# A change to a kernel

A Trainium2 kernel in Tile for eight cores. Each change is traced through the code before it is run; then its result is given, and at the end why.

## The inputs

From the reference program:

~~~python
kernel_name = 'mk_xattn_ffn_d1_seqx_r4_1a51a3'
~~~

The reference program's inputs, by name, type and shape, before any split over the cores:

~~~text
x: bfloat16 [4, 512, 512]
ctx_2048: bfloat16 [4, 512, 512]
L0_xattn_Wh: bfloat16 [4, 128, 128]
L0_xattn_wg_w: bfloat16 [512, 512]
L0_xattn_wo_w: bfloat16 [512, 512]
L0_xattn_gn_gamma: bfloat16 [512]
L0_xattn_gn_beta: bfloat16 [512]
L0_ffn_Wg: bfloat16 [16, 512]
L0_ffn_W1: bfloat16 [16, 352, 512]
L0_ffn_W3: bfloat16 [16, 352, 512]
L0_ffn_W2: bfloat16 [16, 512, 352]
L0_ffn_Ws1: bfloat16 [704, 512]
L0_ffn_Ws3: bfloat16 [704, 512]
L0_ffn_Ws2: bfloat16 [512, 704]
~~~

## The kernel

This version passes the check below.

~~~python
import numpy as np
import ml_dtypes
from contextlib import ExitStack
import concourse.bass as bass
from concourse import mybir
from concourse.masks import make_identity
BF = mybir.dt.bfloat16
F32 = mybir.dt.float32
I32 = mybir.dt.int32
ALU = mybir.AluOpType
ACT = mybir.ActivationFunctionType
AX = mybir.AxisListType
ORDERED = {mybir.EngineType.PE, mybir.EngineType.DVE, mybir.EngineType.Activation}
GROUPS = [list(range(8))]
H, HD, S, D, NB = 4, 128, 512, 512, 4
CAP = 64
LN_EPS = 1e-5
GN_EPS = 1e-3
CH = (0, 128, 224)
SCH = (0, 128, 256, 384, 512, 576)
def input_shard_spec():
    e = ("core_a", "core_b", "hbm")
    return {
        "x": (None, e, None),
    }
def decay_table():
    gam = 1.0 - 2.0 ** (-5.0 - np.arange(H, dtype=np.float64))
    idx = np.arange(S, dtype=np.float64)
    expo = idx[None, :] - idx[:, None]
    dm = np.where(expo[None] <= 0, gam[:, None, None] ** np.minimum(expo, 0)[None], 0.0)
    dm = dm / np.sqrt(dm.sum(-1))[:, None, :] / np.sqrt(HD)
    t = dm.reshape(H, 8, 32, 2, 4, 128).transpose(1, 5, 0, 4, 3, 2)
    t = np.ascontiguousarray(t).reshape(8, 128, H * 4 * 64)
    odd = np.broadcast_to((np.arange(8) % 2)[:, None, None], (8, 128, 2)) ^ np.array([0, 1])
    return np.concatenate([t, odd], axis=2).astype(ml_dtypes.bfloat16)
def kernel(tc, ins, outs):
    with ExitStack() as es:
        es.enter_context(tc.manual_schedule(engines=ORDERED))
        body(tc, ins, outs[0], es)
def body(tc, ins, out, es):
    nc = tc.nc
    V, A, G, T, SP = nc.vector, nc.scalar, nc.gpsimd, nc.tensor, nc.sync
    mtab = nc.inline_tensor(decay_table(), name="decay_table")
    cp = es.enter_context(tc.sbuf_pool(name="const", bufs=1))
    bg = es.enter_context(tc.sbuf_pool(name="big", bufs=2))
    wk = es.enter_context(tc.sbuf_pool(name="work", bufs=2))
    pp = es.enter_context(tc.psum_pool(name="psum", bufs=7))
    att = ExitStack()
    ap = att.enter_context(tc.sbuf_pool(name="attn", bufs=1))
    pw = es.enter_context(tc.psum_pool(name="psumw", bufs=1))
    def ps(shape, dt=F32):
        return pp.tile(shape, dt, name="ps", tag="ps")
    A.preload_act_table_set("natural_log_exp_and_others")
    epst = cp.tile([128, 2], F32, name="epst")
    V.memset(epst[:, 0:1], LN_EPS)
    V.memset(epst[:, 1:2], GN_EPS)
    wz = cp.tile([128, 512], BF, name="wz")
    V.memset(wz[:], 0.0)
    wps = pw.tile([128, 512], F32, name="wps")
    def warm(n, cols=512):
        for _ in range(n):
            T.matmul(wps[:, 0:cols], lhsT=wz[:, 0:128], rhs=wz[:, 0:cols], start=True, stop=True)
    x_sb = ap.tile([128, 2, D], BF, name="x_sb")
    SP.dma_start(out=x_sb[:], in_=ins["x"][:].rearrange("b (s a) d -> (b s) a d", a=2))
    whT = ap.tile([128, H * HD], BF, name="whT")
    SP.dma_start_transpose(out=whT[:], in_=ins["L0_xattn_Wh"][:].rearrange("h d e -> (h d) e"))
    pid = SP.partition_id()
    gb = ap.tile([8, 128], BF, name="gb")
    SP.dma_start(out=gb[0:4, :], in_=ins["L0_xattn_gn_gamma"][:].rearrange("(k p) -> k p", p=128))
    SP.dma_start(out=gb[4:8, :], in_=ins["L0_xattn_gn_beta"][:].rearrange("(k p) -> k p", p=128))
    ctx = bg.tile([128, NB, 4, D], BF, name="ctx", tag="big")
    for b in range(NB):
        SP.dma_start(out=ctx[:, b], in_=ins["ctx_2048"][b].rearrange("(j p) d -> p j d", p=128))
    wg = ap.tile([128, 4, D], BF, name="wg")
    SP.dma_start(out=wg[:], in_=ins["L0_xattn_wg_w"][:].rearrange("(k p) n -> p k n", p=128))
    mtp = ap.tile([128, H * 4 * 64 + 2], BF, name="mtp")
    SP.dma_start(out=mtp[:], in_=mtab[bass.ds(pid, 1)].rearrange("a p f -> (a p) f"))
    mt = mtp[:, 0:H * 256].rearrange("p (h j s) -> p h j s", h=H, j=4)
    wo = ap.tile([128, 4, D], BF, name="wo")
    SP.dma_start(out=wo[:], in_=ins["L0_xattn_wo_w"][:].rearrange("(k p) n -> p k n", p=128))
    wgT = cp.tile([128, 4, 16], BF, name="wgT")
    SP.dma_start_transpose(out=wgT[:], in_=ins["L0_ffn_Wg"][:])
    ws1T = cp.tile([128, 4, 704], BF, name="ws1T")
    ws3T = cp.tile([128, 4, 704], BF, name="ws3T")
    ws2T = cp.tile([128, 6, D], BF, name="ws2T")
    SP.dma_start_transpose(out=ws1T[:], in_=ins["L0_ffn_Ws1"][:])
    SP.dma_start_transpose(out=ws3T[:], in_=ins["L0_ffn_Ws3"][:])
    SP.dma_start_transpose(out=ws2T[:, 0:5], in_=ins["L0_ffn_Ws2"][:, 0:640])
    SP.dma_start_transpose(out=ws2T[:, 5], in_=ins["L0_ffn_Ws2"][:, 576:704])
    w1T = cp.tile([128, 4, 704], BF, name="w1T")
    w3T = cp.tile([128, 4, 704], BF, name="w3T")
    w2T = cp.tile([128, 3, 2 * D], BF, name="w2T")
    for w, n in ((w1T, "L0_ffn_W1"), (w3T, "L0_ffn_W3")):
        SP.dma_start_transpose(out=w[:], in_=ins[n][bass.ds(pid * 2, 2)].rearrange("e i d -> (e i) d"))
    w2f = ins["L0_ffn_W2"][bass.ds(pid * 2, 2)].rearrange("e d i -> (e d) i")
    SP.dma_start_transpose(out=w2T[:, 0:2], in_=w2f[:, 0:256])
    SP.dma_start_transpose(out=w2T[:, 2], in_=w2f[:, 224:352])
    ident = cp.tile([128, 128], BF, name="ident")
    make_identity(nc, ident[:])
    less = ap.tile([128, 128], BF, name="less")
    G.memset(less[:], -1.0 / D)
    tri = cp.tile([128, 128], BF, name="tri")
    G.memset(tri[:], 1.0)
    G.affine_select(out=tri[:], in_=tri[:], compare_op=ALU.is_gt, fill=0.0, base=0,
                    pattern=[[1, 128]], channel_multiplier=-1)
    G.affine_select(out=tri[:], in_=tri[:], compare_op=ALU.not_equal, fill=-128.0, base=0,
                    pattern=[[1, 128]], channel_multiplier=-1)
    avg = cp.tile([128, 128], BF, name="avg")
    G.memset(avg[:], 1.0 / D)
    slot = cp.tile([128, CAP, 16], BF, name="slot")
    G.iota(slot[:], pattern=[[1, CAP], [0, 16]], base=-128, channel_multiplier=0, allow_small_or_imprecise_dtypes=True)
    gm8 = cp.tile([128, 2, 8], F32, name="gm8")
    V.memset(gm8[:], -1.0)
    def rstd_of(dst, var, eps):
        A.activation(dst, var, ACT.Ln, bias=epst[:, eps:eps + 1])
        A.activation(dst, dst, ACT.Exp, scale=-0.5)
    def moments(src):
        st = wk.tile([128, 6], F32, name="st")
        V.bn_stats(st[:], src)
        mv = wk.tile([128, 2], F32, name="mv")
        V.bn_aggr(mv[:], st[:])
        return mv
    def rstd(mv):
        rs = wk.tile([128, 1], F32, name="rs")
        rstd_of(rs[:], mv[:, 1:2], 0)
        return rs
    warm(9)
    xn = ap.tile([128, 2, D], BF, name="xn")
    mvs = [moments(x_sb[:, a]) for a in range(2)]
    rss = [rstd(mv) for mv in mvs]
    for a in range(2):
        V.tensor_scalar(xn[:, a], x_sb[:, a], mvs[a][:, 0:1], rss[a][:], ALU.subtract, ALU.mult)
    whd = lambda h: whT[:, h * 128:(h + 1) * 128]
    gm = ap.tile([128, H, 128], BF, name="gm")
    wbar = ap.tile([128, H, 128], BF, name="wbar")
    wc = ap.tile([128, H, 128], BF, name="wc")
    p = ps([128, H, 128])
    for h in range(H):
        T.matmul(p[:, h], lhsT=whd(h), rhs=whd(h), start=True, stop=True)
    A.copy(gm[:], p[:])
    xnT = ap.tile([128, 4, 256], BF, name="xnT")
    pt = ps([128, 4, 2, 128], BF)
    for a in range(2):
        for k in range(4):
            T.transpose(pt[:, k, a], xn[:, a, k * 128:(k + 1) * 128], ident[:])
    V.tensor_copy(xnT[:], pt[:].rearrange("p k a t -> p k (a t)"))
    p = ps([128, H, 128])
    p2 = ps([128, H, 128])
    for h in range(H):
        T.matmul(p[:, h], lhsT=whd(h), rhs=less[:], start=True, stop=True)
        T.matmul(p2[:, h], lhsT=whd(h), rhs=ident[:], start=True, stop=False)
        T.matmul(p2[:, h], lhsT=whd(h), rhs=less[:], start=False, stop=True)
    A.copy(wbar[:], p[:])
    A.copy(wc[:], p2[:])
    ctxT = bg.tile([128, NB, H, S], BF, name="ctxT", tag="big")
    def flip_ctx(b):
        for hh in range(2):
            p = ps([128, 2, 4, 128], BF)
            for h in range(2):
                for j in range(4):
                    c0 = (2 * hh + h) * 128
                    T.transpose(p[:, h, j], ctx[:, b, j, c0:c0 + 128], ident[:])
            dst = ctxT[:, b, 2 * hh:2 * hh + 2].rearrange("p h t -> p (h t)")
            src = p[:].rearrange("p h j t -> p (h j t)")
            if hh == 0:
                V.tensor_copy(dst, src)
            else:
                A.copy(dst, src)
    qT = ap.tile([128, H, 256], BF, name="qT")
    wT = ap.tile([128, 4, 256], BF, name="wT")
    wG = ap.tile([128, 4, 256], BF, name="wG")
    wB = ap.tile([128, 4, 256], BF, name="wB")
    gbT = cp.tile([128, 8], F32, name="gbT")
    def queries(hh):
        p = ps([128, 2, 256])
        for h in range(2):
            T.matmul(p[:, h], lhsT=gm[:, 2 * hh + h], rhs=xnT[:, 2 * hh + h], start=True, stop=True)
        A.copy(qT[:, 2 * hh:2 * hh + 2], p[:])
    def gate(kk):
        p = ps([128, 2, 256])
        for k2 in range(2):
            for k in range(4):
                c0 = (2 * kk + k2) * 128
                T.matmul(p[:, k2], lhsT=wg[:, k, c0:c0 + 128], rhs=xnT[:, k], start=k == 0, stop=k == 3)
        A.activation(wT[:, 2 * kk:2 * kk + 2], p[:], ACT.Relu)
    def gate_scale(k):
        V.tensor_scalar(wG[:, k], wT[:, k], gbT[:, k:k + 1], None, ALU.mult)
        V.tensor_scalar(wB[:, k], wT[:, k], gbT[:, 4 + k:5 + k], None, ALU.mult)
    at = ap.tile([128, H, 4, 64], BF, name="at")
    uT = ap.tile([128, H, 256], BF, name="uT")
    def scores(h):
        p = ps([128, 4, 64])
        for j in range(4):
            for b in range(NB):
                T.matmul(p[:, j], lhsT=ctxT[:, b, h, j * 128:(j + 1) * 128],
                         rhs=qT[:, h].rearrange("p (a t) -> p a t", a=2)[:, :, b * 32:(b + 1) * 32],
                         start=b == 0, stop=b == 3)
        tm = wk.tile([128, 4, 64], BF, name="tm")
        A.activation(tm[:], p[:], ACT.Abs)
        tb = wk.tile([128, 4, 64], BF, name="tb")
        V.tensor_tensor(tb[:], tm[:], mt[:, h], ALU.mult)
        V.tensor_scalar(at[:, h], tb[:], 1.0, None, ALU.max)
    def mix(h):
        p = ps([128, 2, 128])
        for b in range(NB):
            for j in range(4):
                T.matmul(p[:, :, b * 32:(b + 1) * 32], lhsT=ctx[:, b, j, h * 128:(h + 1) * 128], rhs=at[:, h, j],
                         start=j == 0, stop=j == 3)
        A.copy(uT[:, h], p[:].rearrange("p a t -> p (a t)"))
    def project(h, a):
        for g in range(H):
            T.matmul(po[a][:, g], lhsT=wc[:, h] if g == h else wbar[:, h], rhs=uT[:, h, a * 128:(a + 1) * 128],
                     start=h == 0 and g == 0, stop=h == 3 and g == 3, skip_group_check=True)
    def shift(a, ks):
        for k in ks:
            T.matmul(px[a][:], lhsT=wB[:, k, a * 128:(a + 1) * 128], rhs=wo[:, k], start=False, stop=False)
    pgb = ps([128, 8], BF)
    T.transpose(pgb[:], gb[:], ident[0:8, 0:8])
    V.tensor_copy(gbT[:], pgb[:])
    px = [ps([128, D]) for _ in range(2)]
    for a in range(2):
        T.matmul(px[a][:], lhsT=ident[:], rhs=x_sb[:, a], start=True, stop=False)
    flip_ctx(0)
    queries(0)
    queries(1)
    for b in range(1, NB):
        flip_ctx(b)
    for h in range(H):
        scores(h)
    gate(0)
    mix(0)
    mix(1)
    gate(1)
    po = [ps([128, H, 128]) for _ in range(2)]
    for a in range(2):
        project(0, a)
    mix(2)
    for k in range(4):
        gate_scale(k)
    for a in range(2):
        project(1, a)
    mix(3)
    for a in range(2):
        project(2, a)
    shift(0, range(4))
    project(3, 0)
    project(3, 1)
    t1 = ap.tile([128, 2, 4, 128], BF, name="t1")
    zT = ap.tile([128, 2, 4, 128], BF, name="zT")
    rv = ap.tile([128, 2, 128], F32, name="rv")
    rb = ap.tile([128, 2, 128], BF, name="rb")
    half = lambda t, a: t[:, :, a * 128:(a + 1) * 128]
    sq = []
    for a in range(2):
        s = wk.tile([128, H, 128], BF, name="sq")
        A.activation(s[:], po[a][:], ACT.Square)
        V.tensor_tensor(t1[:, a], po[a][:], half(wG, a), ALU.mult)
        sq.append(s)
    def variance(a):
        pv = ps([128, 128])
        for g in range(H):
            T.matmul(pv[:], lhsT=avg[:], rhs=sq[a][:, g], start=g == 0, stop=g == 3)
        A.activation(rv[:, a], pv[:], ACT.Ln, bias=epst[:, 1:2])
        A.activation(rb[:, a], rv[:, a], ACT.Exp, scale=-0.5)
        V.tensor_tensor(zT[:, a], t1[:, a], rb[:, a].unsqueeze(1).broadcast_to([128, 4, 128]), ALU.mult)
    def residual(a):
        for k in range(4):
            T.matmul(px[a][:], lhsT=zT[:, a, k], rhs=wo[:, k], start=False, stop=k == 3)
    shift(1, (0, 1))
    variance(0)
    shift(1, (2, 3))
    variance(1)
    residual(0)
    residual(1)
    oddf = cp.tile([128, 2], F32, name="oddf")
    G.tensor_copy(oddf[:], mtp[:, H * 256:H * 256 + 2])
    wgP = cp.tile([128, 4, 8, 2], BF, name="wgP")
    wgt = cp.tile([128, 4, 8, 2], BF, name="wgt")
    wg4 = wgT[:].rearrange("p k (s e) -> p k s e", e=2)
    G.tensor_scalar(wgt[:], wg4, oddf[:, 1:2], None, ALU.mult)
    for e in range(2):
        G.tensor_scalar(wgP[:, :, :, e], wg4[:, :, :, 1 - e], oddf[:, 0:1], None, ALU.mult)
    G.tensor_tensor(wgP[:], wgP[:], wgt[:], ALU.add)
    G.memset(ws2T[0:64, 5], 0.0)
    G.memset(w2T[0:32, 2], 0.0)
    att.close()
    fb = es.enter_context(tc.sbuf_pool(name="spill", bufs=1))
    xn2 = cp.tile([128, 2, D], BF, name="xn2")
    x1 = cp.tile([128, 2, D], F32, name="x1")
    xn2T = cp.tile([128, 4, 256], BF, name="xn2T")
    cw = cp.tile([128, 2, 16], BF, name="cw")
    f = cp.tile([128, 2, 16], BF, name="f")
    rk = cp.tile([128, 2, 16], BF, name="rk")
    rt = lambda n, w: wk.tile([128, w], F32, name=n)
    ex, mk, mx = ([rt(n + str(a), w) for a in range(2)] for n, w in (("ex", 16), ("mk", 16), ("mx", 1)))
    def flip_tokens(a, copy):
        p = ps([128, 4, 128], BF)
        for k in range(4):
            T.transpose(p[:, k], xn2[:, a, k * 128:(k + 1) * 128], ident[:])
        copy(half(xn2T, a), p[:])
    def logits(a):
        pl = ps([128, 16])
        for k in range(4):
            T.matmul(pl[:], lhsT=xn2T[:, k, a * 128:(a + 1) * 128], rhs=wgP[:, k].rearrange("p s e -> p (s e)"),
                     start=k == 0, stop=k == 3)
        return pl
    def top(a, pl):
        V.tensor_reduce(mx[a][:], pl[:], AX.X, ALU.max, negate=True)
        A.activation(ex[a][:], pl[:], ACT.Exp, bias=mx[a][:])
    def route(a):
        exg = ex[a][:].rearrange("p (g e) -> p g e", g=4)
        V.tensor_reduce(gm8[:, a, 0:4], exg, AX.X, ALU.max)
        g8 = rt("g8", 8)
        V.max(g8[:], gm8[:, a])
        V.scalar_tensor_tensor(mk[a][:].rearrange("p (g e) -> p g e", g=4),
                               gm8[:, a, 0:4].unsqueeze(2).broadcast_to([128, 4, 4]), g8[:, 1:2],
                               exg, ALU.is_ge, ALU.mult)
        m8 = rt("m8", 8)
        V.max(m8[:], mk[a][:])
        V.tensor_scalar(f[:, a], mk[a][:], m8[:, 3:4], None, ALU.is_ge)
    def weights(a):
        sm = rt("sm", 1)
        V.tensor_reduce(sm[:], ex[a][:], AX.X, ALU.add)
        rc = rt("rc", 1)
        V.reciprocal(rc[:], sm[:])
        V.scalar_tensor_tensor(cw[:, a], mk[a][:], rc[:], f[:, a], ALU.mult, ALU.mult)
    hs = cp.tile([128, 6, 256], BF, name="hs")
    acc = cp.tile([128, 2, D], F32, name="acc")
    def shared_up(a, i):
        p = ps([128, 2, 2, 128])
        for w, wt in enumerate((ws1T, ws3T)):
            for c in range(2):
                c0 = SCH[2 * i + c]
                for k in range(4):
                    T.matmul(p[:, w, c], lhsT=wt[:, k, c0:c0 + 128], rhs=half(xn2T, a)[:, k],
                             start=k == 0, stop=k == 3)
        return a, i, p
    def shared_act(a, i, p):
        sl = wk.tile([128, 2, 128], BF, name="sl")
        A.activation(sl[:], p[:, 0], ACT.Silu)
        V.tensor_tensor(half(hs, a)[:, 2 * i:2 * i + 2], sl[:], p[:, 1], ALU.mult)
    def shared_down(a):
        p = ps([128, D])
        for c in range(6):
            T.matmul(p[:], lhsT=hs[:, c, a * 128:(a + 1) * 128], rhs=ws2T[:, c], start=c == 0, stop=c == 5)
        V.tensor_tensor(acc[:, a], p[:], x1[:, a], ALU.add)
    over = cp.tile([128, 1], I32, name="over")
    def count_over():
        p = ps([128, 2, 16])
        T.matmul(p[:], lhsT=avg[:], rhs=f[:], start=True, stop=True)
        top = wk.tile([128, 1], F32, name="top")
        V.tensor_reduce(top[:], p[:], AX.XY, ALU.max)
        V.tensor_scalar(over[:], top[:], (CAP + 0.5) / D, None, ALU.is_gt)
    def serve_over():
        n = nc.values_load(over[0:1, 0:1], min_val=0, max_val=1)
        with tc.If(n > 0, preferred_fallthrough_block=False):
            wres = cp.tile([128, 2, 8, 2], F32, name="wres")
            V.scalar_tensor_tensor(wres[:].rearrange("p a s e -> p a (s e)"), rk[:], float(CAP - 128), cw[:],
                                   ALU.is_ge, ALU.mult)
            wex = cp.tile([128, 2, 8, 2], F32, name="wex")
            V.tensor_scalar(wex[:], wres[:], oddf[:, 1:2], None, ALU.mult)
            for e in range(2):
                V.scalar_tensor_tensor(wex[:, :, :, e], wres[:, :, :, 1 - e], oddf[:, 0:1], wex[:, :, :, e],
                                       ALU.mult, ALU.add)
            wcol = wex[:].rearrange("p a s e -> p a (s e)")
            with tc.For_i(0, 16, 1) as i:
                wT13 = []
                for n_, nm in (("L0_ffn_W1", "n1"), ("L0_ffn_W3", "n3")):
                    nat = fb.tile([128, 3, D], BF, name="nat", tag="nat")
                    for c in range(3):
                        SP.dma_start(out=nat[:, c], in_=ins[n_][bass.ds(i, 1), CH[c]:CH[c] + 128]
                                     .rearrange("e i d -> (e i) d"))
                    wt = fb.tile([128, 4, 384], BF, name="wt" + nm)
                    for c in range(3):
                        p = ps([128, 4, 128], BF)
                        for k in range(4):
                            T.transpose(p[:, k], nat[:, c, k * 128:(k + 1) * 128], ident[:])
                        V.tensor_copy(wt[:, :, c * 128:(c + 1) * 128], p[:])
                    wT13.append(wt)
                nat2 = fb.tile([128, 4, 352], BF, name="nat2")
                SP.dma_start(out=nat2[:], in_=ins["L0_ffn_W2"][bass.ds(i, 1)]
                             .rearrange("e (k p) i -> p (e k) i", p=128))
                wt2 = fb.tile([128, 3, D], BF, name="wt2")
                for c in range(3):
                    p = ps([128, 4, 128], BF)
                    for k in range(4):
                        T.transpose(p[:, k], nat2[:, k, CH[c]:CH[c] + 128], ident[:])
                    V.tensor_copy(wt2[:, c], p[:].rearrange("p k d -> p (k d)"))
                G.memset(wt2[0:32, 2], 0.0)
                ho = fb.tile([128, 3, 256], BF, name="ho")
                for c in range(3):
                    p = ps([128, 2, 256])
                    for w in range(2):
                        for k in range(4):
                            T.matmul(p[:, w], lhsT=wT13[w][:, k, c * 128:(c + 1) * 128], rhs=xn2T[:, k],
                                     start=k == 0, stop=k == 3)
                    so = fb.tile([128, 256], BF, name="so")
                    A.activation(so[:], p[:, 0], ACT.Silu)
                    V.tensor_tensor(ho[:, c], so[:], p[:, 1], ALU.mult)
                for a in range(2):
                    p = ps([128, D])
                    for c in range(3):
                        T.matmul(p[:], lhsT=ho[:, c, a * 128:(a + 1) * 128], rhs=wt2[:, c],
                                 start=c == 0, stop=c == 2)
                    V.scalar_tensor_tensor(x1[:, a], p[:], wcol[:, a, bass.ds(i, 1)], x1[:, a],
                                           ALU.mult, ALU.add)
    sel = [cp.tile([128, CAP, 16], BF, name=f"sel{i}") for i in range(2)]
    xs = [cp.tile([128, 8, 4, 128], BF, name=f"xs{i}") for i in range(2)]
    xr = [cp.tile([128, 8, 4, 128], BF, name=f"xr{i}") for i in range(2)]
    def rank(a):
        pr = ps([128, 16])
        T.matmul(pr[:], lhsT=tri[:], rhs=f[:, a], start=True, stop=True)
        V.tensor_copy(rk[:, a], pr[:])
    def select(a):
        V.tensor_tensor(sel[a][:], slot[:], rk[:, a].unsqueeze(1).broadcast_to([128, CAP, 16]), ALU.is_equal)
    def by_slot(t):
        return t[:].rearrange("p c (s e) -> p s e c", e=2)
    def pack(a, k):
        for g in range(2):
            p = ps([128, 4, 128])
            T.matmul(p[:].rearrange("p s (e c) -> p s e c", e=2), lhsT=xn2[:, a, k * 128:(k + 1) * 128],
                     rhs=by_slot(sel[a])[:, 4 * g:4 * g + 4], start=True, stop=True)
            if g == 0 or k == 3:
                A.copy(xs[a][:, 4 * g:4 * g + 4, k], p[:])
            else:
                V.tensor_copy(xs[a][:, 4:8, k], p[:])
    def dispatch(a):
        with tc.collective(replica_groups=GROUPS, shared_outs=[xr[a][:]], sems=1, stream=f"xr{a}") as cc:
            (recv,) = cc.sems
            inc = cc.remote_dma_broadcast_einops(
                xr[a][:].rearrange("p r k c -> p r (k c)"), xs[a][:].rearrange("p s k c -> p s (k c)"),
                remote_sem=recv, rearrange="R p S f -> S p R f")
            cc.wait_inc(recv, inc, acquire=[xr[a][:]])
    ret = [cp.tile([128, 8, 128], BF, name=f"ret{i}") for i in range(2)]
    def weigh(a):
        sw = wk.tile([128, CAP, 16], BF, name="sw")
        V.tensor_tensor(sw[:], sel[a][:], cw[:, a].unsqueeze(1).broadcast_to([128, CAP, 16]), ALU.mult)
        sw2 = wk.tile([128, 8, 2, CAP], BF, name="sw2")
        G.tensor_copy(sw2[:], by_slot(sw))
        return sw2
    def weigh_flip(a, sw2):
        p = ps([128, 8, 128], BF)
        for r in range(8):
            T.transpose(p[:, r], sw2[:, r].rearrange("p e c -> p (e c)"), ident[:])
        V.tensor_copy(ret[a][:], p[:])
    def picked(a, e, k):
        base = xr[a][:, 0, k]
        lead = tuple(base.ap[0])
        if e == 0:
            return bass.AP(base.tensor, base.offset, [lead, (1024, 4), (512 + CAP, 2), (1, CAP)])
        return bass.AP(base.tensor, base.offset + 512, [lead, (1024, 4), (CAP - 512, 2), (1, CAP)])
    def up(a, e):
        hT = wk.tile([128, 3, 512], BF, name="hT", bufs=3)
        for c in range(3):
            pa = []
            for w in (w1T, w3T):
                p = ps([128, 512])
                for k in range(4):
                    c0 = e * 352 + CH[c]
                    T.matmul(p[:].rearrange("p (j q c) -> p j q c", q=2, c=CAP), lhsT=w[:, k, c0:c0 + 128],
                             rhs=picked(a, e, k), start=k == 0, stop=k == 3)
                pa.append(p)
            sl = wk.tile([128, 512], BF, name="sle")
            A.activation(sl[:], pa[0][:], ACT.Silu)
            V.tensor_tensor(hT[:, c], sl[:], pa[1][:], ALU.mult)
        return hT
    ys = [cp.tile([128, 1, 8, D], BF, name="ys0"), cp.tile([128, 2, 8, D // 2], BF, name="ys1")]
    def down(a, e, hT, cb=0):
        n = ys[a].shape[3]
        for j in range(4):
            p = ps([128, n])
            for c in range(3):
                T.matmul(p[:], lhsT=hT[:, c, j * 128:(j + 1) * 128],
                         rhs=w2T[:, c, e * D + cb * n:e * D + (cb + 1) * n], start=c == 0, stop=c == 2)
            A.copy(ys[a][0:64, cb, 2 * j + e], p[0:64])
            V.tensor_copy(ys[a][64:128, cb, 2 * j + 1 - e], p[64:128])
    rcv = bg.tile([128, 2, 8 * D], BF, name="rcv", tag="big")
    fa = bg.tile([128, 2, 8 * D], BF, name="fa", tag="big")
    fin = [cp.tile([128, D], BF, name=f"fin{i}") for i in range(2)]
    def block(t, a, cb):
        n = ys[a].shape[3]
        return t[:, a, cb * 8 * n:(cb + 1) * 8 * n].rearrange("p (r f) -> p r f", r=8)
    def to_owner(a, cb=0):
        dst = block(rcv, a, cb)
        with tc.collective(replica_groups=GROUPS, shared_outs=[dst], sems=1, stream=f"rcv{a}{cb}") as cc:
            (recv,) = cc.sems
            inc = cc.remote_dma_broadcast_einops(dst, ys[a][:, cb], remote_sem=recv, rearrange="R p S f -> S p R f")
            cc.wait_inc(recv, inc, acquire=[dst])
    def finish(a, cb=0):
        n = ys[a].shape[3]
        src, dst, cols = block(rcv, a, cb), block(fa, a, cb), slice(cb * n, (cb + 1) * n)
        p = ps([128, n])
        for r in range(8):
            T.matmul(p[:], lhsT=ret[a][:, r], rhs=src[:, r], start=r == 0, stop=r == 7)
        V.tensor_tensor(fin[a][:, cols], p[:], acc[:, a, cols], ALU.add)
        with tc.collective(replica_groups=GROUPS, shared_outs=[dst], sems=1, stream=f"fa{a}{cb}") as cc:
            (recv,) = cc.sems
            inc = cc.remote_dma_broadcast_einops(dst, fin[a][:, cols], remote_sem=recv, repeat="R p f -> S p R f")
            cc.wait_inc(recv, inc, acquire=[dst])
    def store(a, cb=0):
        n = ys[a].shape[3]
        src = block(fa, a, cb)
        return [(SP if b % 2 == 0 else A).dma_start(
            out=out[b].rearrange("(r s a) d -> a s r d", a=2, s=32)[a][:, :, cb * n:(cb + 1) * n],
            in_=src[b * 32:(b + 1) * 32]) for b in range(NB)]
    def normalise(a, mv, rs):
        nb = rt("nb", 1)
        V.scalar_tensor_tensor(nb[:], mv[:, 0:1], -1.0, rs[:], ALU.mult, ALU.mult)
        A.activation(xn2[:, a], px[a][:], ACT.Identity, bias=nb[:], scale=rs[:])
    mv = moments(px[0][:])
    normalise(0, mv, rstd(mv))
    mv = moments(px[1][:])
    rs = rstd(mv)
    warm(4)
    flip_tokens(0, V.tensor_copy)
    normalise(1, mv, rs)
    warm(2)
    pl = logits(0)
    top(0, pl)
    flip_tokens(1, A.copy)
    A.copy(x1[:, 0], px[0][:])
    u = [shared_up(0, 0)]
    route(0)
    pl = logits(1)
    u.append(shared_up(0, 1))
    rank(0)
    top(1, pl)
    select(0)
    A.copy(x1[:, 1], px[1][:])
    route(1)
    u.append(shared_up(0, 2))
    for k in range(4):
        pack(0, k)
    dispatch(0)
    rank(1)
    select(1)
    count_over()
    for i in range(3):
        shared_act(*u[i])
    for a in range(2):
        weights(a)
    u = [shared_up(1, i) for i in range(2)]
    for k in range(4):
        pack(1, k)
    dispatch(1)
    u.append(shared_up(1, 2))
    for i in range(3):
        shared_act(*u[i])
    serve_over()
    sw = [weigh(a) for a in range(2)]
    h0 = up(0, 0)
    h1 = up(0, 1)
    weigh_flip(0, sw[0])
    down(0, 0, h0)
    down(0, 1, h1)
    to_owner(0)
    shared_down(0)
    weigh_flip(1, sw[1])
    h0 = up(1, 0)
    finish(0)
    h1 = up(1, 1)
    store(0)
    down(1, 0, h0, 0)
    down(1, 1, h1, 0)
    to_owner(1, 0)
    down(1, 0, h0, 1)
    down(1, 1, h1, 1)
    to_owner(1, 1)
    shared_down(1)
    warm(4)
    finish(1, 0)
    finish(1, 1)
    store(1, 0)
    store(1, 1)
~~~

## The check

Each version is built for the chip and then run in the instruction-level simulator with its race detector on. The run must end, and the outputs must be finite and agree with the reference within bounds. A version can fail by a data race, a semaphore race, a deadlock, NaN or inf, wrong values, a read of memory that it has not written, or a refusal by the build. The simulator fills memory that was never written with NaN and refuses most reads of bytes that still belong to an earlier tile. Tile gives a tile its slot at its first write; tiles of one tag take their slots in the order in which the code first writes them, while other ready work may be reordered; a deadlock over slots is found when the kernel is built.

## Change 1, to the kernel above

~~~diff
--- before.py
+++ after.py
@@ -56,10 +56,12 @@
     V.memset(epst[:, 1:2], GN_EPS)
     wz = cp.tile([128, 512], BF, name="wz")
     V.memset(wz[:], 0.0)
-    wps = pw.tile([128, 512], F32, name="wps")
-    def warm(n, cols=512):
+    def ps1(shape, dt=F32):
+        return pw.tile(shape, dt, name="ps1", tag="ps1")
+    def warm(n):
+        p = ps1([128, 512])
         for _ in range(n):
-            T.matmul(wps[:, 0:cols], lhsT=wz[:, 0:128], rhs=wz[:, 0:cols], start=True, stop=True)
+            T.matmul(p[:], lhsT=wz[:, 0:128], rhs=wz[:], start=True, stop=True)
     x_sb = ap.tile([128, 2, D], BF, name="x_sb")
     SP.dma_start(out=x_sb[:], in_=ins["x"][:].rearrange("b (s a) d -> (b s) a d", a=2))
     whT = ap.tile([128, H * HD], BF, name="whT")
@@ -71,11 +73,11 @@
     ctx = bg.tile([128, NB, 4, D], BF, name="ctx", tag="big")
     for b in range(NB):
         SP.dma_start(out=ctx[:, b], in_=ins["ctx_2048"][b].rearrange("(j p) d -> p j d", p=128))
-    wg = ap.tile([128, 4, D], BF, name="wg")
-    SP.dma_start(out=wg[:], in_=ins["L0_xattn_wg_w"][:].rearrange("(k p) n -> p k n", p=128))
     mtp = ap.tile([128, H * 4 * 64 + 2], BF, name="mtp")
     SP.dma_start(out=mtp[:], in_=mtab[bass.ds(pid, 1)].rearrange("a p f -> (a p) f"))
     mt = mtp[:, 0:H * 256].rearrange("p (h j s) -> p h j s", h=H, j=4)
+    wg = ap.tile([128, 4, D], BF, name="wg")
+    SP.dma_start(out=wg[:], in_=ins["L0_xattn_wg_w"][:].rearrange("(k p) n -> p k n", p=128))
     wo = ap.tile([128, 4, D], BF, name="wo")
     SP.dma_start(out=wo[:], in_=ins["L0_xattn_wo_w"][:].rearrange("(k p) n -> p k n", p=128))
     wgT = cp.tile([128, 4, 16], BF, name="wgT")
@@ -162,7 +164,7 @@
                     T.transpose(p[:, h, j], ctx[:, b, j, c0:c0 + 128], ident[:])
             dst = ctxT[:, b, 2 * hh:2 * hh + 2].rearrange("p h t -> p (h t)")
             src = p[:].rearrange("p h j t -> p (h j t)")
-            if hh == 0:
+            if hh == 0 or b == NB - 1:
                 V.tensor_copy(dst, src)
             else:
                 A.copy(dst, src)
@@ -242,7 +244,6 @@
     mix(3)
     for a in range(2):
         project(2, a)
-    shift(0, range(4))
     project(3, 0)
     project(3, 1)
     t1 = ap.tile([128, 2, 4, 128], BF, name="t1")
@@ -266,11 +267,13 @@
     def residual(a):
         for k in range(4):
             T.matmul(px[a][:], lhsT=zT[:, a, k], rhs=wo[:, k], start=False, stop=k == 3)
+    shift(0, (0, 1))
+    variance(0)
+    shift(0, (2, 3))
+    variance(1)
     shift(1, (0, 1))
-    variance(0)
+    residual(0)
     shift(1, (2, 3))
-    variance(1)
-    residual(0)
     residual(1)
     oddf = cp.tile([128, 2], F32, name="oddf")
     G.tensor_copy(oddf[:], mtp[:, H * 256:H * 256 + 2])
@@ -372,7 +375,7 @@
                                      .rearrange("e i d -> (e i) d"))
                     wt = fb.tile([128, 4, 384], BF, name="wt" + nm)
                     for c in range(3):
-                        p = ps([128, 4, 128], BF)
+                        p = ps1([128, 4, 128], BF)
                         for k in range(4):
                             T.transpose(p[:, k], nat[:, c, k * 128:(k + 1) * 128], ident[:])
                         V.tensor_copy(wt[:, :, c * 128:(c + 1) * 128], p[:])
@@ -382,14 +385,14 @@
                              .rearrange("e (k p) i -> p (e k) i", p=128))
                 wt2 = fb.tile([128, 3, D], BF, name="wt2")
                 for c in range(3):
-                    p = ps([128, 4, 128], BF)
+                    p = ps1([128, 4, 128], BF)
                     for k in range(4):
                         T.transpose(p[:, k], nat2[:, k, CH[c]:CH[c] + 128], ident[:])
                     V.tensor_copy(wt2[:, c], p[:].rearrange("p k d -> p (k d)"))
                 G.memset(wt2[0:32, 2], 0.0)
                 ho = fb.tile([128, 3, 256], BF, name="ho")
                 for c in range(3):
-                    p = ps([128, 2, 256])
+                    p = ps1([128, 2, 256])
                     for w in range(2):
                         for k in range(4):
                             T.matmul(p[:, w], lhsT=wT13[w][:, k, c * 128:(c + 1) * 128], rhs=xn2T[:, k],
@@ -398,7 +401,7 @@
                     A.activation(so[:], p[:, 0], ACT.Silu)
                     V.tensor_tensor(ho[:, c], so[:], p[:, 1], ALU.mult)
                 for a in range(2):
-                    p = ps([128, D])
+                    p = ps1([128, D])
                     for c in range(3):
                         T.matmul(p[:], lhsT=ho[:, c, a * 128:(a + 1) * 128], rhs=wt2[:, c],
                                  start=c == 0, stop=c == 2)
@@ -507,6 +510,7 @@
         nb = rt("nb", 1)
         V.scalar_tensor_tensor(nb[:], mv[:, 0:1], -1.0, rs[:], ALU.mult, ALU.mult)
         A.activation(xn2[:, a], px[a][:], ACT.Identity, bias=nb[:], scale=rs[:])
+    scrap = cp.tile([128, 1], F32, name="scrap")
     mv = moments(px[0][:])
     normalise(0, mv, rstd(mv))
     mv = moments(px[1][:])
@@ -521,32 +525,31 @@
     A.copy(x1[:, 0], px[0][:])
     u = [shared_up(0, 0)]
     route(0)
+    rank(0)
     pl = logits(1)
+    top(1, pl)
+    A.activation(scrap[:], epst[:, 0:1], ACT.Silu)
     u.append(shared_up(0, 1))
-    rank(0)
-    top(1, pl)
     select(0)
-    A.copy(x1[:, 1], px[1][:])
     route(1)
-    u.append(shared_up(0, 2))
     for k in range(4):
         pack(0, k)
     dispatch(0)
     rank(1)
     select(1)
     count_over()
-    for i in range(3):
+    A.copy(x1[:, 1], px[1][:])
+    for i in range(2):
         shared_act(*u[i])
     for a in range(2):
         weights(a)
-    u = [shared_up(1, i) for i in range(2)]
     for k in range(4):
         pack(1, k)
     dispatch(1)
-    u.append(shared_up(1, 2))
-    for i in range(3):
+    u = [shared_up(0, 2)] + [shared_up(1, i) for i in range(3)]
+    serve_over()
+    for i in range(4):
         shared_act(*u[i])
-    serve_over()
     sw = [weigh(a) for a in range(2)]
     h0 = up(0, 0)
     h1 = up(0, 1)
~~~

### Trace

1. The hunks, in order.
 - `wps` becomes `ps1(...)`: pool `pw`, tag `ps1`, bufs=1, one bank. `warm` draws one tile per call and loses `cols`.
 - The `mtp` load moves ahead of the `wg` load on SP.
 - `flip_ctx` for b=3 copies both halves on DVE.
 - `shift(0, range(4))` leaves its place before `project(3, 0)`; shift/variance/residual are re-ordered (px banks, `wB`, `wo`).
 - Four allocations in `serve_over` move from `ps` to `ps1`.
 - New `scrap` [128,1] F32 in `cp`, written by a Silu.
 - The tail is re-ordered: `rank(0)` earlier, `x1[:,1]` copy later, `shared_up(0,2)` later, `serve_over` before the last four `shared_act`.

2. PSUM total: `pp` bufs=7 and `pw` bufs=1. Largest `ps1` shape is [128,512] F32, or [128,2,256] F32: 2048 bytes, one bank. 7+1=8 banks, the size the Trainium skill's page "PSUM — Partial Sum Buffer" gives. The BF transposes, [128,4,128], take 1024 bytes. Calls are `warm(9)`, `warm(4)`, `warm(2)`, `warm(4)`; none passes `cols`. Closed.

3. Can one `ps1` slot lock up? `warm` writes its tile and nothing reads it, so its release depends only on PE writes. In the loop, c=0 of W1: four transposes, then `V.tensor_copy(wt[...], p[:])`; c=1 waits for that copy, which waits on nothing later. For `ho`, p holds w=0 and w=1 together in one tile, read by Silu and by `V.tensor_tensor`; the next c waits for both. `wT13` holds SBUF tiles, not PSUM ones. For a=0,1 the p is read by `V.scalar_tensor_tensor` before the next. At most one `ps1` tile is ever required at once. No cycle.

4. In `ho`, does the w=1 start damage w=0? The start clears written-bits over the bank, not the data, and group w=0 has run k=0..3 by then. Data survives to the Silu. Closed.

5. The DMA move: `mt` is a view of `mtp`, defined right after its DMA; `wg` is first read in `gate(0)`. Both destinations are distinct tiles with tracked writers. The order of the transposing DMAs among themselves on SP is unaltered. Closed.

6. `flip_ctx(3)`: DVE copies hh=0 and hh=1 into `ctxT[:, 3, 0:2]` and `ctxT[:, 3, 2:4]`. The source is BF PSUM, a read, with one PSUM input, legal on VectorE. Destination halves are disjoint and complete. `scores(0)` follows and reads b=3 through the tile dependency.

7. Accumulation in px. Group a=0: `lhsT=ident[:], rhs=x_sb[:, a], start=True`, then `shift(0, (0, 1))`, `shift(0, (2, 3))`, then `residual(0)` with stop at k=3. Group a=1: start, `shift(1, (0, 1))`, `shift(1, (2, 3))`, `residual(1)`. All four k occur once per a, each before its stop. px[0] and px[1] have separate banks, so neither start clears the other. `wB` comes from `gate_scale(k)`, called for all k before `project(1, a)`. `variance(1)` still precedes `residual(1)`, and `sq[1]` is written before either. Sums agree.

8. Slots there: px 2, po 2 leave 3. `variance(0)` and `variance(1)` each take one pv, released by the Ln. `po` is released after Square and the multiply, both coded earlier. Closed.

9. Space for `scrap`, in bytes per partition. `cp` before it: weights `ws1T, ws3T, w1T, w3T` 4×5632, `ws2T` 6144, `w2T` 6144, xs 16384, xr 16384, ys 16384, x1 4096, acc 4096, sel 4096, ret 4096, hs 3072, slot, xn2, xn2T, fin 2048 each, wz 1024, the rest 1812: 114356. `bg` 2×16384=32768. `wk`: 2×8060 plus hT 3×3072, 25336. `ap` 38916. Sum 211376, if all stood at once. Rounding small tiles up to 32 adds about 560, and `scrap` 32: about 211970, below about 208 KiB. Moreover `ap` is closed before `spill` is opened, and `spill` is 17152. It fits.

10. `scrap` instruction: `A.activation(scrap[:], epst[:, 0:1], ACT.Silu)`. `epst[:, 0:1]` is set by `V.memset(epst[:, 0:1], LN_EPS)`. SBUF to SBUF on ScalarE, F32. Its neighbours on ACT are the Exp of `top(1)` and the copies in `pack(0)`; the last Exp in the code is that of `top(1)`. The result is never read. Silu of 1e-5 is finite.

11. Tail data order. `rank(0)` reads `f[:, 0]` and `tri`; `route(0)` writes `f[:, 0]` just before. `logits(1)` follows `flip_tokens(1, A.copy)`. `select(0)` reads `rk[:, 0]`, written in `rank(0)`. `route(1)` reads `ex[1]` from `top(1)`. `rank(1)` and `count_over` come after `route(1)`. Every producer stands earlier in code, so in-order PE, DVE and ACT streams have no backward dependence.

12. Live `ps` tiles. After `A.copy(x1[:, 0], px[0][:])`: px[1]. Then u00 makes 2; pr or pl 3; u01 makes a standing 3 (px[1], u00, u01). `pack(0, k)` goes through 8 tiles in the 4 others, each released by a copy on ACT or DVE that waits on no later tile. rank(1) and count_over use the same 4. `A.copy(x1[:, 1], px[1][:])` releases px[1]; `for i in range(2)` takes u[0], u[1], list length 2, and releases both. pack(1) has 7 slots. Then `u = [shared_up(0, 2)] + [shared_up(1, i) for i in range(3)]`: 4 live.

13. Could `serve_over` with four live tiles starve? It now draws only `ps1`; nothing in the `If` asks for `ps`. The four are read by `range(4)` of `shared_act` after it, and none of the block's instructions waits on those. Then `up(0, 0)` takes pairs from 7. The old `ps` in the loop would have had 3; the swap makes it independent. Closed.

14. Coverage of `hs`: (0,0), (0,1) in the first loop, (0,2), (1,0), (1,1), (1,2) in the second: six pieces, chunks 0..5 for both halves, before `shared_down`. `wk` tile `sl` has bufs 2 and is consumed at once.

15. `serve_over` inputs: `rk` by rank(0), rank(1); `cw` by `weights(a)` before it; `x1` both halves copied before it; `over` by count_over. Its `x1` update precedes `shared_down`, which reads `x1`. `shared_act` reads no `x1`. Values are kept on both branches.

16. Semaphores: `dispatch(0)` and `dispatch(1)` keep distinct streams, sequence and waits; no collective is moved into or across the `If`. `xs[a]` is written by pack before each.

17. Weighing: no fault remains. The riskiest new access is four PSUM tiles held across the `If`; it is closed by `p = ps1(...)` at all four allocations in the block, with 4 of 7 `ps` slots in use. A residual doubt is how the builder treats open tiles across a dynamic loop. The forecast is a pass.

Verdict before the run: it passes the check (chance of passing: 88 in 100).

### Result

The version passed the check.

## Why change 1 passed

A near version deadlocked:

~~~text
concourse.bass_interp.DeadlockException: Deadlock detected!
Tile ps_945 (needed by I-921, BassTileConditionalBlock from kernel.py::357) is waiting for a slot of tag 'ps' (without tag= or offset=, a tile's tag is its name) of pool 'psum' (bufs=7); only 4 of that tag's slots are held (by ps_839, ps_856, ps_873, ps_890), but this control-flow block can't start until as many are free as its body uses.
If the tiles on a line above must be live at the same time, raise bufs= for their tag or give some of them another tag.
Core 0, ins I-1056, InstActivation from kernel.py::341 deadlocked waiting for instruction I-921, BassTileConditionalBlock from kernel.py::357 to start in instruction I-1056
[cut]
~~~

From that version to this one:

~~~diff
--- before.py
+++ after.py
@@ -57,8 +57,10 @@
     wz = cp.tile([128, 512], BF, name="wz")
     V.memset(wz[:], 0.0)
-    wps = pw.tile([128, 512], F32, name="wps")
-    def warm(n, cols=512):
+    def ps1(shape, dt=F32):
+        return pw.tile(shape, dt, name="ps1", tag="ps1")
+    def warm(n):
+        p = ps1([128, 512])
         for _ in range(n):
-            T.matmul(wps[:, 0:cols], lhsT=wz[:, 0:128], rhs=wz[:, 0:cols], start=True, stop=True)
+            T.matmul(p[:], lhsT=wz[:, 0:128], rhs=wz[:], start=True, stop=True)
     x_sb = ap.tile([128, 2, D], BF, name="x_sb")
     SP.dma_start(out=x_sb[:], in_=ins["x"][:].rearrange("b (s a) d -> (b s) a d", a=2))
@@ -374,5 +376,5 @@
                     wt = fb.tile([128, 4, 384], BF, name="wt" + nm)
                     for c in range(3):
-                        p = ps([128, 4, 128], BF)
+                        p = ps1([128, 4, 128], BF)
                         for k in range(4):
                             T.transpose(p[:, k], nat[:, c, k * 128:(k + 1) * 128], ident[:])
@@ -384,5 +386,5 @@
                 wt2 = fb.tile([128, 3, D], BF, name="wt2")
                 for c in range(3):
-                    p = ps([128, 4, 128], BF)
+                    p = ps1([128, 4, 128], BF)
                     for k in range(4):
                         T.transpose(p[:, k], nat2[:, k, CH[c]:CH[c] + 128], ident[:])
@@ -391,5 +393,5 @@
                 ho = fb.tile([128, 3, 256], BF, name="ho")
                 for c in range(3):
-                    p = ps([128, 2, 256])
+                    p = ps1([128, 2, 256])
                     for w in range(2):
                         for k in range(4):
@@ -400,5 +402,5 @@
                     V.tensor_tensor(ho[:, c], so[:], p[:, 1], ALU.mult)
                 for a in range(2):
-                    p = ps([128, D])
+                    p = ps1([128, D])
                     for c in range(3):
                         T.matmul(p[:], lhsT=ho[:, c, a * 128:(a + 1) * 128], rhs=wt2[:, c],
~~~

The easiest place to break was `serve_over()`, now called while the four tiles of `u = [shared_up(0, 2)] + [shared_up(1, i) for i in range(3)]` are unread. Their readers, `for i in range(4): shared_act(*u[i])`, come after the block in ACT's manual order.

The near version shows the cost. Its block body drew `p = ps(...)`. Tag `ps` has 7 slots; the message names 4 holders, so 3 were free, and it states the deciding rule: the block "can't start until as many are free as its body uses". The 4 slots could be freed only after the reads in `shared_act`, whose activations wait for that block. I-1056 is one of its Silus: line 341 stands 16 lines above the `tc.If` of line 357, and that line is `A.activation(sl[:], p[:, 0], ACT.Silu)`. The message does not print how many slots the body needs.

All four allocations in the body are now `ps1(...)`, so the block asks nothing of `ps`. Its one `ps1` slot is free on entry: `warm` now draws a fresh tile per call, and the last call before the block is `warm(2)`, whose matmuls nothing later holds. A persistent `wps` beside `ps1` would have needed a ninth bank (not run). In the kernel before the change, `serve_over()` stood after the last `shared_act`, so no shared tile was open.

On a chip. No chip run of this version is shown, and a pass in the simulator leaves that open.

The trace in hindsight. The forecast was right. Step 13 decided it: "It now draws only `ps1`", with step 3 for the single slot. Step 13 did not have the message's rule, that the near version's block can't start until as many `ps` slots are free as its body uses; it went by what the block draws and by holders and readers, which suffices here.

One false number: step 9's "the rest 1812". The remaining `const` tiles add to 1716, and only with 1716 do its items give the 114356 it states; that total and 211376 recount correctly.

Step 17's doubt about "open tiles across a dynamic loop" was a guess at the builder. The pass settles it for this kernel, and the near version's message states the rule.

To carry over. When a Tile control-flow block is moved ahead of the readers of open tiles, compare the slots its body needs per tag with those still free at its start, and where too few are free, check that enough of that tag's holders are released by work that is not ordered behind the block.
